# A change to a kernel

A Trainium2 kernel in raw Bass for eight cores. Each change is traced through the code before it is run; then its result is given, and at the end why.

## The inputs

From the reference program:

~~~python
kernel_name = 'mk_prb_d1_jaxref_r4_0fa56d'
~~~

The reference program's inputs, by name, type and shape, before any split over the cores:

~~~text
L0_attn_hidden_states: float32 [1, 2048, 512]
L0_attn_Wq: float32 [512, 512]
L0_attn_Wk: float32 [512, 512]
L0_attn_Wv: float32 [512, 512]
L0_attn_Wo: float32 [512, 512]
L0_attn_Wg1: float32 [16, 512]
L0_attn_Wg2: float32 [512, 16]
L0_attn_o_norm_weight: float32 [16]
L0_ffn_A: float32 [8, 64, 512]
L0_ffn_B: float32 [8, 512, 64]
L0_ffn_Wr: float32 [8, 512]
L0_ffn_br: float32 [8]
~~~

## The kernel

This version passes the check below. Parts that the changes do not touch are left out, as marked.

~~~python
from contextlib import ExitStack
import numpy as np
import concourse.bass as bass
from concourse import mybir
CORES = 8
P = 128
S = 2048
D = 512
NH = 32
HD = 16
HH = HD // 2
CH = 64
NCH = S // CH
TOPK = 4
NE = 8
RANK = 64
KT = D // P
ST = S // P
BW = 512
NB = S // BW
NQ = S // CORES
QT = NQ // P
VW = HD + 1
NPART = 3
SLOTS = 6
KR = SLOTS * HD
PART_ROWS = ((0, 3 * HD), (3 * HD, 5 * HD), (5 * HD, 6 * HD))
# ... lines 28 to 30 left out
NEG = -1e30
MASK = -float(2 ** 46)
SENT = 3.0e38
# ... lines 34 to 46 left out
NP_ = len(RUN0)
# ... lines 48 to 72 left out
PV_FIRST = {1, 2, 3, 4}
PV_LAST = {14, 15, 12, 11}
V_BANKS = (0, 1, 6)
W_MEAN = (6, 0)
# ... lines 77 to 89 stand in the diff
    if value > 0:
        eng.wait_ge(sem, value)
def loop_misc(h):
    uses = []
    if (h + 7) % HB == 0 and 2 <= (h + 7) // HB < NHB:
        uses.append(("gates", (h + 7) // HB))
    if 1 <= h + 1 < NH:
        uses.append(("max", h + 1))
# ... lines 98 to 104 stand in the diff
def misc_at(what, i):
    return MISC_USES.index((what, i))
def masks_at(h):
    return misc_at("masks", 0) if h < HB else misc_at("max", h - 2)
def rows_of(h):
    return (h, h + 2) if h and HB <= h + 2 < NH else (h,)
def build(nc, x, xt, xq, wqkv, wlr, wg2, wo, wa, wb, onorm, br, rope, ropeq, krows, cbias, fut, perm, identf, identb, tri,
          own, pick, sel, means, out):
    q_parts = nc.dram_tensor("q_parts", (NPART, NH, HD, NQ), BF16, kind="Internal").ap()
    k_parts = nc.dram_tensor("k_parts", (NPART, NH, HD, S), BF16, kind="Internal").ap()
    m_parts = nc.dram_tensor("m_parts", (NH, HD, NPART, NCH), BF16, kind="Internal").ap()
# ... lines 116 to 118 left out
    with ExitStack() as ctx:
# ... lines 120 to 123 left out
        ps = ctx.enter_context(nc.psum_tensor("ps", [P, 8, BW], F32))
# ... lines 125 to 138 left out
        idb = sb("idb", [P, P], BF16)
        tri_sb = sb("tri_sb", [P, CH], BF16)
        own_sb = sb("own_sb", [P, 2, P], BF16)
        cbias_sb = sb("cbias_sb", [P, QT, NCH], F32)
        fut_sb = sb("fut_sb", [P, QT, NCH], BF16)
        pick_sb = sb("pick_sb", [P, QT, NP_], F32)
# ... lines 145 to 148 left out
        qstack = sb("qstack", [P, NH, NQ], BF16)
        mstack = sb("mstack", [P, NH, NCH], BF16)
        maskq = sb("maskq", [P, NH, QT, NCH], BF16)
        raw = vall[:, 0:2 * KT * D].rearrange("p (w k n) -> p w k n", w=2, k=KT)
        tokens = qstack[:].rearrange("p h c -> p (h c)").bitcast(F32).rearrange("p (s t d) -> p s t d", s=2, d=D)
        x_sb, xt_sb = tokens[:, 0], tokens[:, 1]
        mean_sb = maskq[:].rearrange("p h t c -> p (h t c)").bitcast(F32)[:, 0:P]
        wq_sb = carve("A", KT * D).rearrange("p (k n) -> p k n", k=KT)
        prod = kstack[:].rearrange("p s c -> p (s c)").bitcast(F32).rearrange("p (s k c) -> p s k c", s=2, k=4)
        wa_sb = wq_sb
        rot = carve("A", 8 * BW).rearrange("p (s k c) -> p s k c", s=4, k=2)
        cs = carve("A", 4 * BW).rearrange("p (s k c) -> p s k c", s=2, k=2)
        csq = carve("A", 2 * NQ).rearrange("p (k c) -> p k c", k=2)
        parts = carve("A", 4 * NPART * BW).bitcast(BF16).rearrange("p (s k a c) -> p s k a c", s=4, k=2, a=NPART)
        wlr_sb = carve("A", KT * 24).rearrange("p (k n) -> p k n", k=KT)
        stats = carve("A", 4 * 6).rearrange("p (t k) -> p t k", t=4)
        mv = carve("A", 4 * 2).rearrange("p (t k) -> p t k", t=4)
        rstd = carve("A", NB * 4).rearrange("p (n t) -> p n t", n=NB)
# ... lines 167 to 170 left out
        lexp = carve("A", QT * NE).rearrange("p (t e) -> p t e", t=QT)
        lsum = carve("A", QT)
        br_sb = carve("A", NE)
        wg2_sb = carve("A", D)
        ew = sb("ew", [P, QT, NE], F32)
        ksum = sb("ksum", [P, 4, NCH], F32)
        kmT = csq.rearrange("p k c -> p (k c)")
        kmean = sb("kmean", [P, 4, NCH], F32)
        kmp = sb("kmp", [P, 4, NPART, NCH], BF16)
        perm_sb = sb("perm_sb", [P, NCH], F32)
# ... lines 181 to 203 left out
        wb_sb = carve("B", KT * D).rearrange("p (k n) -> p k n", k=KT)
# ... lines 205 to 216 left out
        ld_x = [sem(f"ld_x{i}") for i in range(NB)]
# ... lines 218 to 223 left out
        folded = sem("folded")
# ... lines 225 to 229 left out
        ld_ropeq = sem("ld_ropeq")
        ld_wq = sem("ld_wq")
        ld_small = sem("ld_small")
        ld_const = sem("ld_const")
        ld_rows = sem("ld_rows")
        ld_wb = sem("ld_wb")
        ld_res = sem("ld_res")
        ld_b = sem("ld_b")
        ld_gate = sem("ld_gate")
# ... lines 239 to 242 left out
        ln_step = sem("ln_step")
# ... lines 244 to 246 left out
        x_split = sem("x_split")
        xnq_ready = sem("xnq_ready")
        proj_done = sem("proj_done")
        proj_read = sem("proj_read")
# ... lines 251 to 257 left out
        st_part = [sem(f"st_part{i}") for i in range(4)]
# ... lines 259 to 262 left out
        rt_step = sem("rt_step")
        rt_exp = sem("rt_exp")
        ld_q = sem("ld_q")
# ... lines 266 to 281 left out
        hw_done = sem("hw_done")
# ... lines 283 to 287 left out
        h_done = sem("h_done")
# ... lines 289 to 323 left out
        def lowest(ops, eng, v):
            wd = unit_width(v)
            eng.wait_ge(mid_done, v + 1)
            wait(eng, lo_done, v)
            ops.tensor_tensor(parts[:, v % 4, :, 2, 0:wd], rot[:, v % 4, :, 0:wd], parts[:, v % 4, :, 1, 0:wd],
                              ALU.subtract).then_inc(lo_done, 1)
        def residual(ops, eng, v):
            w, g, n = UNITS[v]
            wd = unit_width(v)
            eng.wait_ge(hi_done, v + 1)
            wait(eng, ks_done, sum(1 for i in UNITS[:v + 1] if i[0]))
            wait(eng, res_done, v)
            ops.tensor_tensor(rot[:, v % 4, :, 0:wd], rot[:, v % 4, :, 0:wd], parts[:, v % 4, :, 0, 0:wd],
                              ALU.subtract).then_inc(res_done, 1)
        def masked(ops, eng, bt):
            eng.wait_ge(tk_step, 3 * bt + 3)
            mq = maskq[:, HB * bt:HB * bt + HB, :, :]
            ops.tensor_scalar(mq, ghit[:, :, :, 0:NCH], HIT, MASK, ALU.is_lt, ALU.mult).then_inc(mk_step, 1)
            eng.wait_ge(mk_step, bt + 1)
            ops.tensor_tensor(mq, mq, fut_sb[:].unsqueeze(1).broadcast_to((P, HB, QT, NCH)), ALU.add).then_inc(mask_ready, 1)
        @block.sync
        def _(sp):
            def load_x(b):
                sp.dma_start(x_sb, xr[:, 4 * b:4 * b + 4, :]).then_inc(ld_x[b], 16)
            def load_xt(b):
                sp.wait_ge(x_split, KT * b)
                sp.dma_start(xt_sb, xt[:, :, b * BW:(b + 1) * BW]).then_inc(ld_xt, 16)
            def load_rope(n):
                sp.dma_start(cs[:, n % 2], rope[:, :, n * BW:(n + 1) * BW]).then_inc(ld_rope[n % 2], 16)
            for k in range(KT):
                sp.dma_start(raw[:, 0, k, :], wqkv[1, :, k, :]).then_inc(ld_wk[k], 16)
            for k in range(KT):
                sp.dma_start(xt_sb[:, k, :], xt[:, k, 0:BW]).then_inc(ld_xt0[k], 16)
            sp.dma_start(raw[:, 1], wqkv[2]).then_inc(ld_wv, 16)
            load_x(0)
            sp.dma_start(idf[:], identf).then_inc(ld_id, 16)
# ... lines 360 to 376 stand in the diff
                    sp.dma_start(dst[r0:r1], src[a].unsqueeze(1).broadcast_to((HD, n) + tuple(src.shape[2:]))).then_inc(done, 16)
            def load_stack(h):
                load_parts(kstack[:, h % RING, :], k_parts[:, h], ld_stack[h % RING])
            def store_parts(u):
                w, g, n = UNITS[u]
                sp.wait_ge(lo_done, u + 1)
                wd = unit_width(u)
                dst = (q_parts, k_parts)[w]
                for half in range(2):
                    sp.dma_start(
# ... lines 387 to 438 stand in the diff
            sp.wait_ge(b_init, 1)
            sp.dma_start(xres, xqr).then_inc(ld_res, 16)
            for dst, src in ((sel_sb, sel), (means_sb, means), (onorm_sb, onorm), (wo_sb, wo)):
                sp.dma_start(dst, src).then_inc(ld_b, 16)
# ... lines 443 to 450 left out
        def _(pe):
# ... lines 452 to 461 left out
                    mm = pe.matmul(ps[:, W_MEAN[i], :], mean_sb, raw[:, i, k, :], start=(k == 0), stop=(k == KT - 1))
                mm.then_inc(w_mean, 1)
            def spread(n):
                if n == 0:
# ... lines 466 to 471 stand in the diff
                mm.then_inc(spread_done, 1)
            def turn_queries():
                pe.wait_ge(xq_ready, 1)
                for k in range(KT):
# ... lines 476 to 479 left out
            def project_first(u):
                for k in range(KT):
                    pe.wait_ge(wl_done, k + 1)
                    pe.wait_ge(x_split, k + 1)
                    for half in range(2):
                        m = 2 * UNITS[u][1] + half
# ... lines 486 to 488 left out
                mm.then_inc(proj_done, 1)
            def project_keys(u, half):
                w, g, n = UNITS[u]
                m = 2 * g + half
                if half == 0:
                    wait(pe, proj_read, u - 1)
                for k in range(KT):
                    if half == 0:
                        pe.wait_ge(wl_done, k + 1)
                        pe.wait_ge(x_split, KT * n + k + 1)
                    for a, b in ((wh, xh), (wl, xh), (wh, xl)):
                        mm = pe.matmul(pbank(u, half), a[:, 0, k, m * P:(m + 1) * P], b[:, n % 2, k, :],
                                       start=(k == 0 and a is wh and b is xh), stop=(k == KT - 1 and b is xl))
                if half == 1:
                    mm.then_inc(proj_done, 1)
            def project_queries(u):
                pe.wait_ge(ld_wq, 16)
                pe.wait_ge(xnq_ready, 1)
                wait(pe, proj_read, u - 1)
                for half in range(2):
                    m = 2 * UNITS[u][1] + half
                    for k in range(KT):
                        mm = pe.matmul(pbank(u, half), wq_sb[:, k, m * P:(m + 1) * P], xnq[:, k, :],
                                       start=(k == 0), stop=(k == KT - 1))
                mm.then_inc(proj_done, 1)
            def v_tile(t):
                n, at = t // 4, t % 4 * P
                if t == 0:
                    pe.wait_ge(wlv_done, 2)
                if V_BANKS[t % len(V_BANKS)] == ROW_BANK:
                    pe.wait_ge(folded, FOLDS_BEFORE_V[n])
                if t == V_BANKS.index(TURN_BANK):
                    pe.wait_ge(xnq_ready, 1)
                wait(pe, v_read, t + 1 - len(V_BANKS))
                for k in range(KT):
                    for a, b in ((xh, wh), (xh, wl), (xl, wh)):
                        mm = pe.matmul(ps[:, V_BANKS[t % len(V_BANKS)], :], a[:, n % 2, k, at:at + P], b[:, 1, k, :],
                                       start=(k == 0 and a is xh and b is wh), stop=(k == KT - 1 and a is xl))
                mm.then_inc(v_done, 1)
            def misc_free(what, i):
                wait(pe, misc_read, misc_at(what, i))
            def low_rank():
                pe.wait_ge(ld_small, 48)
                for k in range(KT):
                    mm = pe.matmul(MISC[0:24, 0:NQ], wlr_sb[:, k, :], xnq[:, k, :], start=(k == 0), stop=(k == KT - 1))
                mm.then_inc(misc_done, 1)
            def turn_logits():
                misc_free("logits", 0)
# ... lines 537 to 539 left out
            def gates(bt):
                misc_free("gates", bt)
                pe.wait_ge(ld_m, 96)
                for r in range(HB):
                    for t in range(QT):
                        h, at = HB * bt + r, (QT * r + t) * NCH
                        mm = pe.matmul(MISC[:, at:at + NCH], qstack[0:KR, h, t * P:(t + 1) * P], mstack[0:KR, h, :],
# ... lines 547 to 556 left out
            def max_rows(h):
# ... lines 558 to 561 left out
                for n, i in enumerate(heads):
                    for t in range(QT):
                        at = (QT * n + t) * P
                        mm = pe.transpose(MISCB[KR:P, at:at + P], maskq[:, i, t, :], idb[:], tile_position=(0, KR))
# ... lines 566 to 573 left out
            def piece(h, n):
                i = NP_ * h + n
                wait(pe, s1_read, i - 1)
                if n == 0:
                    pe.wait_ge(misc_read, masks_at(h) + 1)
                    pe.wait_ge(ld_stack[h % RING], 48 * (h // RING + 1))
                    if h == 0:
                        pe.wait_ge(ld_rows, 16)
                for quad in range(4):
                    q, r = (RUN0, RUN1)[quad // 2][n]
                    at, o = 32 * quad, S1[i % 2][32 * quad:32 * quad + 32, :]
                    key, q0 = KEYS[q][0] + BW * r, Q_AT[q] + 32 * (quad % 2)
                    mm = pe.matmul(o, qstack[0:P - 1, h, q0:q0 + 32], kstack[0:P - 1, h % RING, key:key + BW],
                                   start=True, stop=(r > 0), tile_position=(0, at))
                for quad in range(4):
                    at, o = 32 * quad, S1[i % 2][32 * quad:32 * quad + 32, :]
                    if (RUN0, RUN1)[quad // 2][n][1] == 0:
                        mm = pe.matmul(o[:, 0:CH], idb[:, at:at + 32], tri_sb[:], start=False, stop=True, tile_position=(0, at))
                mm.then_inc(s1_done, 1)
            def scores(h, g):
                i = NG * h + g
                wait(pe, exp_done, i - 1)
# ... lines 596 to 599 left out
                dst = s2_pair(i)
                for j in PV_ORDER[g]:
                    at, (q0, q1) = TILE_AT[j][1], q_range(j)
                    mm = pe.matmul(dst[:, at:at + q1 - q0], kstack[:, h % RING, j * P:(j + 1) * P], qstack[:, h, q0:q1],
                                   start=True, stop=(j > 1))
                    if j <= 1:
                        mm = pe.matmul(dst[:, at + P * j:at + P * j + P], idb[:], own_sb[:, j, :], start=False, stop=True)
                mm.then_inc(s2_done, 1)
            def values(h, g):
                i = NG * h + g
                pe.wait_ge(exp_done, i + 1)
                if g == 0:
                    wait(pe, pv_read, h)
# ... lines 613 to 617 left out
            def turn_means():
                pe.wait_ge(ks_done, 8)
                misc_free("km turned", 0)
                for i in range(4):
                    mm = pe.transpose(MISC[0:NCH, i * P:(i + 1) * P], ksum[:, i, :], idf[:])
                mm.then_inc(misc_done, 1)
            def order_means():
                misc_free("km ordered", 0)
                for i in range(4):
                    mm = pe.matmul(MISC[:, i * NCH:(i + 1) * NCH], kmT[0:NCH, i * P:(i + 1) * P], perm_sb[0:NCH, :],
                                   start=True, stop=True)
                mm.then_inc(misc_done, 1)
            def gate_factor():
                pe.wait_ge(proj_read, NU)
                pe.wait_ge(ld_gate, 32)
                for j in range(KT):
                    pe.matmul(ps[:, 2 + j // 2, (j % 2) * NQ:(j % 2 + 1) * NQ], wg2_sb[0:HD, j * P:(j + 1) * P], lr[0:HD, :],
                              start=True, stop=True).then_inc(g_done, 1)
            keep_busy(WARM_UP)
            weight_mean(0)
            project_first(0)
            weight_mean(1)
            project_keys(1, 0)
# ... lines 641 to 647 stand in the diff
                    project_keys(u, 1)
                    spread(n)
                    project_keys(u + 1, 0)
                    project_keys(u + 1, 1)
                if n < NB - 2:
# ... lines 653 to 672 stand in the diff
            def expert(t):
                if t == 0:
                    pe.wait_ge(sig_done, 2)
                    pe.wait_ge(xn_split, 1)
# ... lines 677 to 691 left out
            def expert_output(t, k):
                if t == 0 and k == 0:
                    pe.wait_ge(hm_done, 2)
                    pe.wait_ge(ld_wb, 16)
                mm = pe.matmul(ps[:, 4 + t, :], hm[:, k, t * P:(t + 1) * P], wb_sb[:, k, :], start=(k == 0), stop=(k == KT - 1))
# ... lines 697 to 700 left out
            pe.wait_ge(ld_q, 96)
            pe.wait_ge(ld_const, 16 * 6)
            gates(0)
            turn_hidden()
            gates(1)
# ... lines 706 to 710 left out
            piece(0, 0)
            piece(0, 1)
            expert_output(1, 1)
            piece(0, 2)
            piece(0, 3)
            expert_output(0, 2)
            piece(0, 4)
            piece(1, 0)
            expert_output(0, 3)
            piece(1, 1)
            max_rows(0)
            expert_output(1, 2)
            piece(1, 2)
            piece(1, 3)
            expert_output(1, 3)
            piece(1, 4)
# ... lines 727 to 757 left out
            for h in range(NH + 1):
# ... lines 759 to 761 left out
                for what, i in uses:
                    if what == "gates":
                        gates(i)
                if h + 2 < NH:
                    piece(h + 2, 0)
                if h >= 1:
                    values(h - 1, 1)
                if h + 2 < NH:
# ... lines 770 to 780 stand in the diff
                if h + 2 < NH:
                    piece(h + 2, 3)
                if h == NH - 2:
                    pe.wait_ge(s1_read, NP_ * NH)
# ... lines 785 to 789 left out
                if h + 2 < NH:
                    piece(h + 2, 4)
# ... lines 792 to 805 left out
        def _(act):
            def deviations(n):
                act.wait_ge(ln_step, 3 * n + 3)
                nc.scalar.activation(rstd[:, n, :], rstd[:, n, :], ACT.Sqrt).then_inc(ln_sqrt, 1)
# ... lines 810 to 820 left out
            def query_rows():
                act.wait_ge(tp_done, 1)
                turned = ps[:, TURN_BANK:TURN_BANK + 2, :].rearrange("p b (k c) -> p (b k) c", c=NQ)
                nc.scalar.copy(xnq[:, :, 0:CH], turned[:, :, CH:2 * CH])
                nc.scalar.copy(xnq[:, :, CH:2 * CH], turned[:, :, 0:CH])
                nc.scalar.copy(xnq[:, :, 2 * CH:NQ], turned[:, :, 2 * CH:NQ]).then_inc(xnq_ready, 1)
            def v_copy(t):
                if t == 0:
                    act.wait_ge(ones_set, 1)
                if t % 4 == 0:
                    act.wait_ge(ln_inv, t // 4 + 1)
                act.wait_ge(v_done, t + 1)
                nc.scalar.activation(v4[:, :, t, 0:HD], ps[:, V_BANKS[t % len(V_BANKS)], :].rearrange("p (h d) -> p h d", h=NH),
                                     ACT.Copy, scale=rstd[:, t // 4, t % 4:t % 4 + 1]).then_inc(v_read, 1)
            def high(u):
                wd = unit_width(u)
                act.wait_ge(rot_done, u + 1)
                if u >= 4:
                    act.wait_ge(st_part[u % 4], 32 * (u // 4))
                nc.scalar.copy(parts[:, u % 4, :, 0, 0:wd], rot[:, u % 4, :, 0:wd]).then_inc(hi_done, 1)
            def middle(u):
                wd = unit_width(u)
                act.wait_ge(res_done, u + 1)
                nc.scalar.copy(parts[:, u % 4, :, 1, 0:wd], rot[:, u % 4, :, 0:wd]).then_inc(mid_done, 1)
# ... lines 845 to 849 left out
            deviations(0)
# ... lines 851 to 857 left out
            v_copy(0)
            high(0)
            v_copy(1)
            high(1)
            middle(0)
            v_copy(2)
            deviations(1)
            middle(1)
            v_copy(3)
            for k in range(KT):
                token_high(2, k)
            high(2)
            v_copy(4)
            v_copy(5)
            high(3)
            deviations(2)
            v_copy(6)
            middle(2)
            v_copy(7)
            for k in range(KT):
# ... lines 878 to 908 stand in the diff
                nc.scalar.activation(sig[:, 2 * i:2 * i + 2, :].rearrange("p k c -> p (k c)"), ps[:, 2 + i, :],
                                     ACT.Sigmoid).then_inc(sig_done, 1)
            for t in range(13, ST):
                v_copy(t)
            act.wait_ge(b_init, 1)
            nc.scalar.activation(scratch, idf[:, 0:1], ACT.Exp)
            def first_mask_rows():
                act.wait_ge(misc_done, misc_at("masks", 0) + 1)
                nc.scalar.copy(qstack[KR:P, 0:HB, :].rearrange("p h c -> p (h c)"), MISCB[KR:P, :]).then_inc(misc_read, 1)
            def max_rows(h):
                act.wait_ge(misc_done, misc_at("max", h) + 1)
                heads = rows_of(h)
                nc.scalar.copy(qstack[KR:P, h:heads[-1] + 1:2, :],
# ... lines 922 to 934 left out
            def exponential(h, g):
                i = NG * h + g
                act.wait_ge(s2_done, i + 1)
                wait(act, pv_done, i - PROBS + 1)
                nc.scalar.activation(prob[:, i % PROBS, 0:WIDTH[g]], s2_pair(i)[:, 0:WIDTH[g]], ACT.Exp,
                                     scale=float(HD) ** -0.5).then_inc(exp_done, 1)
# ... lines 941 to 945 left out
            def merged_rows(bt):
                act.wait_ge(misc_done, misc_at("merge", bt) + 1)
                nc.scalar.activation(sq_at[bt], MISC[:, 0:NQ], ACT.Square).then_inc(sq_done, 1)
                wait(act, u_done, bt - 1)
                nc.scalar.copy(merged[:, bt % 2, :], MISC[:, 0:NQ]).then_inc(misc_read, 1)
            def roots(i):
                act.wait_ge(ms_turned, i + 1)
                quarters = slice(0, KT - 1) if i == 0 else slice(KT - 1, KT)
                turned = ps[:, i, NQ:2 * NQ].rearrange("p (t j n) -> p t j n", t=QT, n=32)
                nc.scalar.activation(norm.rearrange("p t (j n) -> p t j n", j=KT)[:, :, quarters, :],
                                     turned[:, :, quarters, 0:2 * HB], ACT.Sqrt).then_inc(sqrt_done, 1)
# ... lines 957 to 985 left out
        def _(dve):
# ... lines 987 to 993 left out
            def statistics(n):
                dve.wait_ge(ld_x[n], 16)
                for t in range(4):
                    cp = nc.vector.bn_stats(stats[:, t, :], x_sb[:, t, :])
                cp.then_inc(ln_step, 1)
                dve.wait_ge(ln_step, 3 * n + 1)
                for t in range(4):
                    cp = nc.vector.bn_aggr(mv[:, t, :], stats[:, t, :])
                cp.then_inc(ln_step, 1)
                dve.wait_ge(ln_step, 3 * n + 2)
                nc.vector.tensor_scalar(rstd[:, n, :], mv[:, :, 1], LN_EPS, None, ALU.add).then_inc(ln_step, 1)
            def inverse_deviations(n):
                dve.wait_ge(ln_sqrt, n + 1)
                nc.vector.reciprocal(rstd[:, n, :], rstd[:, n, :]).then_inc(ln_inv, 1)
# ... lines 1008 to 1013 left out
            def fold(n):
                dve.wait_ge(ld_rope[n % 2], 16 * (n // 2 + 1))
                dve.wait_ge(spread_done, n + 1)
                nc.vector.tensor_tensor(cs[:, n % 2], cs[:, n % 2], ps[:, ROW_BANK, :].unsqueeze(1).broadcast_to((P, 2, BW)),
                                        ALU.mult).then_inc(folded, 1)
            def route():
                nc.vector.memset(lg[:, :, NE:LP], SENT)
                nc.vector.memset(lmax8, SENT)
                dve.wait_ge(ld_small, 48)
                dve.wait_ge(misc_done, misc_at("logits", 0) + 1)
                nc.vector.tensor_tensor(
                    lg[:, :, 0:NE], MISC[:, 0:48].rearrange("p (t r) -> p t r", t=QT)[:, :, 16:16 + NE],
                    br_sb.unsqueeze(1).broadcast_to((P, QT, NE)), ALU.add).then_inc(misc_read, 1)
                dve.wait_ge(misc_read, misc_at("logits", 0) + 1)
                nc.vector.tensor_reduce(lmax8[:, :, 0:1], lg[:, :, 0:NE], AX.X, ALU.max).then_inc(rt_step, 1)
                dve.wait_ge(rt_step, 1)
                for t in range(QT):
                    cp = nc.vector.match_replace(lghit[:, t, :], lmax8[:, t, :], lg[:, t, :], HIT)
                cp.then_inc(rt_step, 1)
                nc.vector.tensor_tensor(lexp, lg[:, :, 0:NE], lmax8[:, :, 0:1].broadcast_to((P, QT, NE)),
                                        ALU.subtract).then_inc(rt_step, 1)
            def route_weight():
                dve.wait_ge(rt_exp, 1)
                nc.vector.tensor_reduce(lsum, lexp, AX.X, ALU.add).then_inc(rt_step, 1)
                dve.wait_ge(rt_step, 4)
                nc.vector.tensor_scalar(lsum, lsum, float(RANK), None, ALU.mult).then_inc(rt_step, 1)
                dve.wait_ge(rt_step, 5)
                nc.vector.reciprocal(lsum, lsum).then_inc(rt_step, 1)
                dve.wait_ge(rt_step, 6)
                nc.vector.scalar_tensor_tensor(out=ew[:], in0=lghit[:, :, 0:NE], scalar=HIT,
                                               in1=lsum.unsqueeze(2).broadcast_to((P, QT, NE)),
                                               op0=ALU.is_equal, op1=ALU.mult).then_inc(rt_step, 1)
# ... lines 1046 to 1048 left out
            def token_low(b, k):
                n = KT * b + k
                dve.wait_ge(xh_done, n + 1)
                nc.vector.tensor_tensor(xl[:, b % 2, k, :], xt_sb[:, k, :], xh[:, b % 2, k, :].bitcast(F32),
                                        ALU.subtract).then_inc(x_split, 1)
            def rotate(u):
                w, g, n = UNITS[u]
                wd = unit_width(u)
                if w:
                    dve.wait_ge(folded, n + 1)
                else:
                    dve.wait_ge(ld_ropeq, 16)
                dve.wait_ge(proj_done, u + 1)
                wait(dve, rot_done, u - 1)
                lo, hi = pbank(u, 0), pbank(u, 1)
                tab = cs[:, n % 2] if w else csq
# ... lines 1065 to 1069 left out
                nc.vector.tensor_tensor(pr[:, 3], hi, cos, ALU.mult).then_inc(proj_read, 1)
            def key_sums(v):
                w, g, n = UNITS[v]
                dve.wait_ge(rot_done, v + 1)
                nc.vector.tensor_reduce(ksum[:, 2 * g:2 * g + 2, 8 * n:8 * n + 8],
                                        rot[:, v % 4].rearrange("p a (c k) -> p a c k", k=CH), AX.X,
                                        ALU.add).then_inc(ks_done, 1)
# ... lines 1077 to 1083 left out
            statistics(0)
            inverse_deviations(0)
# ... lines 1086 to 1090 left out
            fold(0)
            rotate(0)
            rotate(1)
            key_sums(0)
            statistics(1)
            key_sums(1)
            inverse_deviations(1)
            for k in range(KT):
                token_low(2, k)
            fold(1)
            rotate(2)
            rotate(3)
            statistics(2)
            key_sums(2)
            key_sums(3)
            inverse_deviations(2)
            for k in range(KT):
# ... lines 1108 to 1129 stand in the diff
            dve.wait_ge(misc_read, misc_at("km ordered", 0) + 1)
            nc.vector.tensor_copy(kmp[:, :, 0, :], kmean[:]).then_inc(km_step, 1)
            dve.wait_ge(km_step, 1)
            nc.vector.tensor_tensor(kmean[:], kmean[:], kmp[:, :, 0, :], ALU.subtract).then_inc(km_step, 1)
            dve.wait_ge(km_step, 2)
            nc.vector.tensor_copy(kmp[:, :, 1, :], kmean[:]).then_inc(km_step, 1)
            dve.wait_ge(km_step, 3)
# ... lines 1137 to 1145 stand in the diff
            dve.wait_ge(ld_const, 16 * 6)
            def biased(bt):
                at = misc_at("gates", bt)
                dve.wait_ge(misc_done, at + 1)
                wait(dve, tk_step, 3 * bt)
                nc.vector.tensor_tensor(gate[:, :, :, 0:NCH], MISC[:, 0:HB * QT * NCH].rearrange("p (h t c) -> p h t c", h=HB, t=QT),
                                        cbias_sb[:].unsqueeze(1).broadcast_to((P, HB, QT, NCH)), ALU.add).then_inc(misc_read, 1)
            def largest(bt, r):
                if r == 0:
                    dve.wait_ge(misc_read, misc_at("gates", bt) + 1)
                for t in range(QT):
                    cp = nc.vector.max(top8[:, r, t, :], gate[:, r, t, 0:NCH])
                if r == HB - 1:
                    cp.then_inc(tk_step, 1)
            def chosen(bt, r):
                if r == 0:
# ... lines 1162 to 1164 left out
                    wait(dve, mk_step, bt)
# ... lines 1166 to 1169 left out
            def piece(h, n):
                i = NP_ * h + n
                dve.wait_ge(s1_done, i + 1)
                nc.vector.tensor_reduce(mxp[:, h % 2, n:n + 1], S1[i % 2], AX.X, ALU.max).then_inc(s1_read, 1)
            def maxima_own(h):
                dve.wait_ge(s1_read, NP_ * (h + 1))
                nc.vector.tensor_tensor(mxs, mxp[:, h % 2, :].unsqueeze(1).broadcast_to((P, QT, NP_)), pick_sb[:],
                                        ALU.add).then_inc(mx_step, 1)
            def maxima(h):
                dve.wait_ge(mx_step, h + 1)
                dve.wait_ge(misc_done, masks_at(h) + 1)
                nc.vector.tensor_reduce(maskq[:, h, :, NCH - 1:NCH], mxs, AX.X, ALU.max).then_inc(mx_ready, 1)
            def weigh(t):
                dve.wait_ge(h_done, t + 1)
                nc.vector.tensor_tensor(hw[:, t, :].rearrange("p (e r) -> p e r", e=NE),
                                        ps[:, 2 + t, :].rearrange("p (e r) -> p e r", e=NE),
                                        ew[:, t, :].unsqueeze(2).broadcast_to((P, NE, RANK)), ALU.mult).then_inc(hw_done, 1)
            weigh(0)
            weigh(1)
            for bt in range(2):
                biased(bt)
# ... lines 1191 to 1196 left out
            for n in range(NP_):
                piece(0, n)
            maxima_own(0)
            piece(1, 0)
            maxima(0)
            for n in range(1, NP_):
                piece(1, n)
            def inverse(i):
# ... lines 1205 to 1209 left out
                nc.vector.tensor_copy(wide[:, :, HD * at.start:HD * at.stop].rearrange("p t (n d) -> p t n d", d=HD),
                                      norm[:, :, at].unsqueeze(3).broadcast_to((P, QT, n, HD))).then_inc(norm_done, 1)
# ... lines 1212 to 1219 left out
            for h in range(NH + 1):
                if h + 2 < NH:
                    piece(h + 2, 0)
                if h + 1 < NH:
                    maxima_own(h + 1)
                if h + 2 < NH:
                    piece(h + 2, 1)
# ... lines 1227 to 1232 left out
                for n in range(2, NP_):
                    if h + 2 < NH:
                        piece(h + 2, n)
# ... lines 1236 to 1265 left out
        def _(pool):
# ... lines 1267 to 1274 left out
            nc.gpsimd.memset(v4[:, :, :, HD:VW], 1.0).then_inc(ones_set, 1)
            def rotation_sums(u):
                wd = unit_width(u)
                pool.wait_ge(proj_read, u + 1)
                wait(pool, lo_done, u - 3)
# ... lines 1280 to 1286 stand in the diff
                for v in (u, u + 1):
# ... lines 1288 to 1302 stand in the diff
            pool.wait_ge(ld_const, 16 * 6)
            masked(nc.gpsimd, pool, 1)
            pool.wait_ge(ld_res, 16)
            pool.wait_ge(e_read, QT)
# ... lines 1307 to 1334 left out
def kernel(L0_attn_hidden_states, L0_attn_Wq, L0_attn_Wk, L0_attn_Wv, L0_attn_Wo, L0_attn_Wg1, L0_attn_Wg2,
# ... lines 1336 to 1342 left out
    x = np.asarray(L0_attn_hidden_states).reshape(NCH, CH, D)
    halves = np.arange(D).reshape(2, 16, 2, HH).transpose(0, 2, 1, 3).reshape(-1)
    wqkv = np.stack([tiled(np.asarray(L0_attn_Wq).T[:, halves]), tiled(np.asarray(L0_attn_Wk).T[:, halves]),
                     tiled(np.asarray(L0_attn_Wv).T)])
    wlr = tiled(np.concatenate([np.asarray(L0_attn_Wg1).T, np.asarray(L0_ffn_Wr).T], axis=1))
    inv = (np.float32(1.0) / np.float32(10000.0) ** (np.arange(0, HD, 2, dtype=np.float32) / np.float32(HD))).astype(np.float32)
    after = np.arange(CH)[None, :] > np.arange(CH)[:, None]
    tri = np.tile(np.where(after, MASK, 0.0), (2, 1)).astype(bf)
    full, none, late = np.full((CH, CH), MASK), np.zeros((CH, CH)), np.where(after.T, MASK, 0.0)
    own = np.stack([np.block([[full, late], [late, none]]),
                    np.block([[late, full], [none, late]])], axis=1).astype(bf)
    pick = np.full((P, QT, NP_), -SENT, np.float32)
    for half, run in enumerate((RUN0, RUN1)):
        for t, names in enumerate(("CD", "BA")):
            for n, (q, _) in enumerate(run):
                if q in names:
                    pick[CH * half:CH * half + CH, t, n] = 0.0
# ... lines 1360 to 1362 left out
    for e in range(2):
        for r in range(4):
            sel[32 * r:32 * r + HD, e, HD * e:HD * e + HD] = np.eye(HD)
            sel[32 * r + HD, e, HD - HD * e:2 * HD - HD * e] = 1.0
            means[32 * r + HD * e:32 * r + HD * e + HD, e, 2 * r + e] = 1.0 / HD
            means[32 * r + HD - HD * e, e, 2 * r + e] = RMS_EPS
            onorm[32 * r + HD * e:32 * r + HD * e + HD, e] = np.asarray(L0_attn_o_norm_weight).reshape(HD)
    rows = np.arange(D).reshape(KT, 2, HB, HD).transpose(0, 2, 1, 3).reshape(-1)
    shared = {
        "wqkv": wqkv, "wlr": wlr, "wg2": np.ascontiguousarray(np.asarray(L0_attn_Wg2).T[:, rows]),
        "wo": tiled(np.asarray(L0_attn_Wo).T[rows]), "wa": tiled(np.asarray(L0_ffn_A).reshape(NE * RANK, D).T),
        "wb": tiled(np.asarray(L0_ffn_B).transpose(0, 2, 1).reshape(NE * RANK, D)),
        "onorm": onorm, "br": np.asarray(L0_ffn_br),
        "identf": np.eye(P, dtype=np.float32), "identb": np.eye(P).astype(bf), "tri": tri, "own": own, "pick": pick,
# ... lines 1377 to 1383 left out
    for c in range(CORES):
# ... lines 1385 to 1387 left out
        gates = [n for n in range(NCH) if n != d] + [d]
# ... lines 1389 to 1391 left out
        cbias = np.where(future, NEG, np.where(ids == tok[:, :, None], -NEG, 0.0)).astype(np.float32)
# ... lines 1393 to 1411 left out
~~~

## The check

Each version is built for the chip and then run in the instruction-level simulator with its race detector on. The run must end, and the outputs must be finite and agree with the reference within bounds. A version can fail by a data race, a semaphore race, a deadlock, NaN or inf, wrong values, a read of memory that it has not written, or a refusal by the build. The simulator fills memory that was never written with NaN and refuses most reads of bytes that still belong to an earlier tile. The race detector takes semaphore waits and drains, with what follows from them, as order. Queue order serves between TensorE's matmuls and transposes, except in the row-tile case below; on another engine it does not order a compute instruction's write after an earlier compute instruction's read, whatever the distance. It also counts as data races, when nothing orders them, two engines on one PSUM bank and 32-partition quadrant, reads included; two matmuls from different row tiles of one tiling mode into one bank and quadrant; and two Pool instructions in which different Q7 cores both read or both write the same 16 partitions, the cores being counted from each operand's start partition. A wait on an engine's compute instruction covers its earlier compute instructions. Most reads of SBUF or PSUM bytes last written under another tensor's name are refused, padding included.

## Change 1, to the kernel above

~~~diff
--- before.py
+++ after.py
@@ -77,13 +77,11 @@
 ROW_BANK = 1
 TURN_BANK = 6
 WARM_UP = 16
-UNITS = [(1, g, n) for n in range(3) for g in range(2)] + [(0, 0, 0), (0, 1, 0)] + [(1, g, 3) for g in range(2)]
+UNITS = [(1, g, n) for n in range(NB) for g in range(2)] + [(0, 0, 0), (0, 1, 0)]
 NU = len(UNITS)
 def first_unit(n):
     return UNITS.index((1, 0, n))
 FOLDS_BEFORE_V = (1, 2, 4, 4)
-DVE_RES = (NU - 2, NU - 1)
-DVE_LOW = (NU - 1,)
 def unit_width(u):
     return BW if UNITS[u][0] else NQ
 def wait(eng, sem, value):
@@ -98,7 +96,7 @@
     if h >= HB and h % HB == 0:
         uses.append(("merge", h // HB - 1))
     return uses
-MISC_USES = [("low rank", 0), ("logits", 0), ("km turned", 0), ("km ordered", 0), ("gates", 0), ("gates", 1), ("masks", 0),
+MISC_USES = [("low rank", 0), ("km turned", 0), ("km ordered", 0), ("logits", 0), ("gates", 0), ("gates", 1), ("masks", 0),
              ("max", 0)]
 for _h in range(NH + 1):
     MISC_USES += loop_misc(_h)
@@ -360,17 +358,20 @@
             load_rope(0)
             load_xt(1)
             load_rope(1)
-            def load_queries_side():
-                sp.dma_start(wq_sb, wqkv[0]).then_inc(ld_wq, 16)
-                sp.dma_start(csq, ropeq).then_inc(ld_ropeq, 16)
-                sp.dma_start(wlr_sb, wlr).then_inc(ld_small, 16)
-                sp.dma_start(br_sb, br.partition_broadcast(P)).then_inc(ld_small, 16)
-                sp.dma_start(perm_sb[0:NCH, :], perm).then_inc(ld_small, 16)
-                sp.dma_start(wg2_sb[0:HD, :], wg2).then_inc(ld_gate, 16)
+            sp.dma_start(wlr_sb, wlr).then_inc(ld_small, 16)
+            sp.dma_start(br_sb, br.partition_broadcast(P)).then_inc(ld_small, 16)
+            sp.dma_start(perm_sb[0:NCH, :], perm).then_inc(ld_small, 16)
+            sp.dma_start(wg2_sb[0:HD, :], wg2).then_inc(ld_gate, 16)
+            load_xt(2)
             sp.wait_ge(tp_done, 1)
             load_x(1)
-            load_queries_side()
-            load_xt(2)
+            sp.dma_start(wq_sb, wqkv[0]).then_inc(ld_wq, 16)
+            sp.dma_start(csq, ropeq).then_inc(ld_ropeq, 16)
+            for dst, src in ((idb[:], identb), (tri_sb[:], tri), (own_sb[:], own), (cbias_sb[:], cbias),
+                             (fut_sb[:], fut), (pick_sb[:], pick)):
+                sp.dma_start(dst, src).then_inc(ld_const, 16)
+            sp.wait_ge(proj_read, first_unit(0) + 2)
+            load_rope(2)
             def load_parts(dst, src, done):
                 for a, (r0, r1) in enumerate(PART_ROWS):
                     n = (r1 - r0) // HD
@@ -387,52 +388,42 @@
                         dst[:, 16 * g:16 * g + 16].rearrange("a h (d two) c -> two (h d) a c", two=2)
                         [half][:, :, n * BW:n * BW + wd],
                         parts[:, u % 4, half, :, 0:wd]).then_inc(st_part[u % 4], 16)
-            store_parts(0)
+            load_xt(3)
             sp.wait_ge(ln_step, 3 * 2)
             load_x(2)
-            sp.wait_ge(proj_read, first_unit(0) + 2)
-            load_rope(2)
+            store_parts(0)
             store_parts(1)
-            load_xt(3)
             sp.wait_ge(ln_step, 3 * 3)
             load_x(3)
             sp.wait_ge(proj_read, first_unit(1) + 2)
             load_rope(3)
-            store_parts(2)
-            for dst, src in ((idb[:], identb), (tri_sb[:], tri), (own_sb[:], own), (cbias_sb[:], cbias),
-                             (fut_sb[:], fut), (pick_sb[:], pick)):
-                sp.dma_start(dst, src).then_inc(ld_const, 16)
-            for u in range(3, 6):
+            for u in range(2, 6):
                 store_parts(u)
-            sp.wait_ge(proj_done, 8)
+            sp.wait_ge(proj_done, NU)
             sp.dma_start(wa_sb, wa).then_inc(ld_gate, 16)
-            for u in (6, 7):
-                store_parts(u)
-            sp.wait_ge(x_split, NB * KT)
-            sp.wait_ge(ln_step, 3 * NB)
-            for s in (2, 3):
-                sp.wait_ge(st_part[s], 64)
-            for r0, r1 in PART_ROWS:
-                n = (r1 - r0) // HD
-                for a in range(n):
-                    sp.dma_start(qstack[r0 + a:r1:n, :, :], q_parts[a].rearrange("h d c -> d h c")).then_inc(ld_q, 16)
             sp.wait_ge(rot_done, NU)
             sp.dma_start(kstack[KR:P, :, :], krows.unsqueeze(1).broadcast_to((NCH, RING, S))).then_inc(ld_rows, 16)
-            store_parts(NU - 2)
             sp.wait_ge(km_step, 5)
             for g in range(2):
                 sp.dma_start(m_parts[16 * g:16 * g + 16].rearrange("h (d two) a c -> (h d) two (a c)", two=2),
                              kmp[:, 2 * g:2 * g + 2, :, :].rearrange("p i a c -> p i (a c)")).then_inc(st_km, 16)
-            store_parts(NU - 1)
+            for u in range(6, NU):
+                store_parts(u)
             sp.wait_ge(st_km, 32)
             for a, (r0, r1) in enumerate(PART_ROWS):
                 n = (r1 - r0) // HD
                 for i in range(n):
                     sp.dma_start(mstack[r0 + i:r1:n, :, :], m_parts[:, :, a, :].rearrange("h d c -> d h c")).then_inc(ld_m, 16)
+            sp.wait_ge(x_split, NB * KT)
+            sp.wait_ge(ln_step, 3 * NB)
             for s in range(4):
                 sp.wait_ge(st_part[s], 32 * len(range(s, NU, 4)))
+            for r0, r1 in PART_ROWS:
+                n = (r1 - r0) // HD
+                for a in range(n):
+                    sp.dma_start(qstack[r0 + a:r1:n, :, :], q_parts[a].rearrange("h d c -> d h c")).then_inc(ld_q, 16)
+            sp.dma_start(wb_sb, wb).then_inc(ld_wb, 16)
             load_stack(0)
-            sp.dma_start(wb_sb, wb).then_inc(ld_wb, 16)
             for h in range(1, RING):
                 load_stack(h)
             sp.wait_ge(misc_done, misc_at("km ordered", 0) + 1)
@@ -466,6 +457,7 @@
                     pe.wait_ge(ld_id, 16)
                 pe.wait_ge(ln_inv, n + 1)
                 wait(pe, v_read, (0, 4, 8, 8)[n])
+                wait(pe, folded, n)
                 for t in range(4):
                     mm = pe.matmul(ps[:, ROW_BANK, t * P:(t + 1) * P], rstd[:, n, t:t + 1].broadcast_to((P, P)), idf[:],
                                    start=True, stop=True)
@@ -641,7 +633,7 @@
             project_keys(1, 1)
             spread(0)
             turn_queries()
-            for n in range(NB - 1):
+            for n in range(NB):
                 if n:
                     u = first_unit(n)
                     project_keys(u, 0)
@@ -653,20 +645,15 @@
                     for t in range(4 * n, 4 * n + 4):
                         v_tile(t)
             low_rank()
-            project_queries(6)
-            project_queries(7)
+            project_queries(NU - 2)
+            project_queries(NU - 1)
+            turn_means()
+            v_tile(8)
+            order_means()
+            v_tile(9)
             turn_logits()
-            project_keys(NU - 2, 0)
-            project_keys(NU - 2, 1)
-            spread(NB - 1)
-            project_keys(NU - 1, 0)
-            project_keys(NU - 1, 1)
-            for t in range(8, 11):
+            for t in range(10, 13):
                 v_tile(t)
-            turn_means()
-            v_tile(11)
-            order_means()
-            v_tile(12)
             gate_factor()
             for t in range(13, ST):
                 v_tile(t)
@@ -770,11 +757,11 @@
                     piece(h + 2, 1)
                 if h >= 1:
                     values(h - 1, 2)
-                if h + 2 < NH:
-                    piece(h + 2, 2)
                 if h < NH:
                     scores(h, 1)
                     scores(h, 2)
+                if h + 2 < NH:
+                    piece(h + 2, 2)
                 for what, i in uses:
                     if what == "max":
                         max_rows(i)
@@ -878,31 +865,32 @@
                 token_high(3, k)
             middle(3)
             high(4)
+            deviations(3)
+            middle(4)
+            high(5)
+            middle(5)
             act.wait_ge(misc_done, misc_at("low rank", 0) + 1)
             nc.scalar.copy(lr[0:24, :], MISC[0:24, 0:NQ]).then_inc(misc_read, 1)
-            deviations(3)
-            high(5)
-            middle(4)
-            middle(5)
-            act.wait_ge(rt_step, 3)
-            nc.scalar.activation(lexp, lexp, ACT.Exp).then_inc(rt_exp, 1)
             high(6)
             high(7)
             middle(6)
-            middle(7)
             high(8)
-            v_copy(8)
-            v_copy(9)
-            middle(8)
-            high(9)
-            v_copy(10)
+            act.wait_ge(proj_read, NU)
             act.wait_ge(misc_done, misc_at("km turned", 0) + 1)
             nc.scalar.copy(kmT[0:NCH, :], MISC[0:NCH, :]).then_inc(misc_read, 1)
+            high(9)
+            v_copy(8)
+            middle(7)
+            middle(8)
+            v_copy(9)
             middle(9)
-            v_copy(11)
             act.wait_ge(ld_gate, 32)
             nc.scalar.copy(xnh, xnq[:]).then_inc(xn_high, 1)
+            v_copy(10)
+            v_copy(11)
             nc.scalar.copy(wah, wa_sb).then_inc(wa_high, 1)
+            act.wait_ge(rt_step, 3)
+            nc.scalar.activation(lexp, lexp, ACT.Exp).then_inc(rt_exp, 1)
             v_copy(12)
             for i in range(2):
                 act.wait_ge(g_done, 2 * i + 2)
@@ -1108,22 +1096,18 @@
                 token_low(3, k)
             fold(2)
             rotate(4)
+            statistics(3)
             key_sums(4)
             rotate(5)
-            statistics(3)
+            inverse_deviations(3)
+            fold(3)
             rotate(6)
-            inverse_deviations(3)
             key_sums(5)
             rotate(7)
-            route()
-            route_weight()
-            fold(3)
+            key_sums(6)
             rotate(8)
+            key_sums(7)
             rotate(9)
-            key_sums(8)
-            key_sums(9)
-            residual(nc.vector, dve, 8)
-            residual(nc.vector, dve, 9)
             dve.wait_ge(misc_done, misc_at("km ordered", 0) + 1)
             nc.vector.tensor_scalar(kmean[:], MISC[:, 0:4 * NCH].rearrange("p (i c) -> p i c", i=4), 1.0 / CH, None,
                                     ALU.mult).then_inc(misc_read, 1)
@@ -1137,9 +1121,14 @@
             nc.vector.tensor_tensor(kmean[:], kmean[:], kmp[:, :, 1, :], ALU.subtract).then_inc(km_step, 1)
             dve.wait_ge(km_step, 4)
             nc.vector.tensor_copy(kmp[:, :, 2, :], kmean[:]).then_inc(km_step, 1)
+            residual(nc.vector, dve, NU - 2)
+            residual(nc.vector, dve, NU - 1)
+            route()
+            lowest(nc.vector, dve, NU - 2)
             lowest(nc.vector, dve, NU - 1)
             dve.wait_ge(xn_high, 1)
             nc.vector.tensor_tensor(xnl, xnq[:], xnh.bitcast(F32), ALU.subtract).then_inc(xn_split, 1)
+            route_weight()
             dve.wait_ge(lo_done, NU)
             dve.sem_inc(b_init, 1)
             nc.vector.memset(gate[:, :, :, NCH:GW], SENT)
@@ -1280,7 +1269,7 @@
                 pr = prod[:, u % 2, :, 0:wd]
                 nc.gpsimd.tensor_tensor(rot[:, u % 4, 0, 0:wd], pr[:, 0], pr[:, 1], ALU.subtract)
                 nc.gpsimd.tensor_tensor(rot[:, u % 4, 1, 0:wd], pr[:, 2], pr[:, 3], ALU.add).then_inc(rot_done, 1)
-            for n in range(NB - 1):
+            for n in range(2):
                 u = first_unit(n)
                 rotation_sums(u)
                 rotation_sums(u + 1)
@@ -1288,15 +1277,20 @@
                     residual(nc.gpsimd, pool, v)
                 for v in (u, u + 1):
                     lowest(nc.gpsimd, pool, v)
+            rotation_sums(4)
+            residual(nc.gpsimd, pool, 4)
+            rotation_sums(5)
+            lowest(nc.gpsimd, pool, 4)
+            residual(nc.gpsimd, pool, 5)
             rotation_sums(6)
+            lowest(nc.gpsimd, pool, 5)
             rotation_sums(7)
-            for v in (6, 7):
-                residual(nc.gpsimd, pool, v)
-            for v in (6, 7):
-                lowest(nc.gpsimd, pool, v)
+            residual(nc.gpsimd, pool, 6)
             rotation_sums(8)
             rotation_sums(9)
-            lowest(nc.gpsimd, pool, 8)
+            residual(nc.gpsimd, pool, 7)
+            lowest(nc.gpsimd, pool, 6)
+            lowest(nc.gpsimd, pool, 7)
             pool.wait_ge(wa_high, 1)
             for k in range(KT):
                 nc.gpsimd.tensor_tensor(wal[:, k, :], wa_sb[:, k, :], wah[:, k, :].bitcast(F32), ALU.subtract).then_inc(wa_split, 1)
~~~

### Trace

1. Hunks in order.
- `UNITS`: keys become u=0..7 and queries u=8,9. `DVE_RES` and `DVE_LOW` go.
- `MISC_USES`: low rank 0, km turned 1, km ordered 2, logits 3.
- SP: small loads and constants move earlier; `load_xt`, `load_rope` and the stores are reordered; the q loads follow all stores; wb precedes `load_stack(0)`.
- PE: `spread` waits for `folded`; the projection, mean and v tile order changes (`proj_*`, `x_split`, banks 0, 1, 6, MISC); `piece(h+2,2)` follows `scores`.
- ACT: order of high/middle/v_copy, the kmT copy, xnh, wah and lexp.
- DVE: key_sums(6),(7); residual(8),(9) and lowest(8),(9) after the kmp steps; route late.
- Pool: units 4..7 interleaved, without lowest(8).

2. PE projections. `wait(pe, proj_read, u - 1)` for u=2 asks 1, for u=6 asks 5, for u=9 asks 8. `proj_read` 8 means units up to 7 are read, so the unit two back is finished. `pbank` is left out, but this alternation is the distance the wait already supports. Keys u=6 ask `x_split` 13..16, block 3. Unit 7 skips that wait, yet follows unit 6 on PE.

3. Is ROW_BANK overwritten early? `spread(3)` waits `ln_inv` 4, `v_read` 8 and `folded` 3. The last v tile in bank 1 is t=7, read by v_copy(7), and fold(2) is covered by `folded` 3. v_tile(10) uses bank 1 and waits `folded` 4. `spread(n)` now also has `wait(pe, folded, n)`.

4. Does SP block a producer it needs? `load_xt(2)` asks `x_split` 8, from block 1 splits, which precede statistics(1) and so do not need `load_x(1)` (the DVE lines just before `fold(0)` are left out; block 1 can only be split there, as block 2 comes next). `load_xt(3)` asks 12: token_low(2) follows inverse_deviations(1), which needs x(1), issued already. `load_x(2)` asks `ln_step` 6, `load_x(3)` 9. Rope(2) asks `proj_read` 2 and rope(3) 4, covering the rotates that read those `cs` slots. store_parts(0) now sits behind `load_xt(3)`; its first dependent is high(4), after token_high(3), so nothing earlier waits for it.

5. Middle trips on the four engines. statistics(3) needs ld_x[3], issued after `ln_step` 9. key_sums(4) gives `ks_done` 5 and Pool residual(4) passes. rotate(5) gives `proj_read` 6 for rotation_sums(5). ACT deviations(3) needs `ln_step` 12, then middle(4) gives `mid_done` 5 for lowest(4). fold(3) needs spread(3), which needs inverse_deviations(3), placed before it. rotate(6) needs `rot_done` 5, before Pool's residual(5) wait; residual(5) needs `ks_done` 6, from key_sums(5) after rotate(6). No cycle.

6. Last trips. high(6) and high(7) ask st_part[2], st_part[3] ≥ 32, stores 2 and 3. high(8) asks st_part[0] ≥ 64, store 4 (`lo_done` 5). high(9) asks st_part[1] ≥ 64, store 5 (`lo_done` 6). All four come before SP's `sp.wait_ge(proj_done, NU)`. rotation_sums(8) asks `lo_done` 5 and (9) asks 6; lowest(5) stands after rotation_sums(6). rotate(8) asks `rot_done` 7, rotate(9) asks 8. residual(7) asks `ks_done` 8, from key_sums(7) before rotate(9). The chain closes.

7. Are the rot slots safe? rotation_sums(8) writes slot 0 with `lo_done` ≥ 5, so unit 4 is past high, middle and lowest. residual(8) on DVE asks `ks_done` 8, `hi_done` 9, `res_done` 8; lowest(8) asks `mid_done` 9 and `lo_done` 8, from Pool lowest(7). residual(9) needs high(9), which precedes middle(8) on ACT. The counter order is kept across Pool and DVE.

8. MISC. Reads: ACT lr 1, ACT kmT 2, DVE kmean 3, DVE logits 4. PE order is low_rank, turn_means, order_means, turn_logits, with frees 1, 2, 3. turn_means waits `ks_done` 8; lr is covered by `misc_read` 3. gates(0) waits 4. The indices match the execution order.

9. kmT is `csq`. Does ACT overwrite it while rotate(8) or (9) reads? `act.wait_ge(proj_read, NU)` is 10, incremented by rotate(9)'s last instruction. This line closes it. That wait is reachable: rotate(9) needs rotation_sums(7) and project_queries(9).

10. End of the prologue. DVE waits for km ordered: order_means needs v_tile(8), whose `v_read` 6 is long met. route needs turn_logits after v_tile(9), `v_read` 7. v_tile(11) asks 9 and v_tile(12) asks 10. ACT's `rt_step` 3 wait follows xnh, so DVE's `xn_high` wait before route_weight is met; route_weight then gets `rt_exp`. wa overwrites wq after `proj_done` 10, the query projections' end. `ld_gate` 32 needs only that load and wg2.

11. Is xnh written under live v tile inputs? It now precedes v_copy(10) and (11). Its carve is left out; wah stays after v_copy(11). Nothing printed shows an overlap.

12. Does B storage race with route_weight? Its last reads of lghit and lsum come after lowest(9), so neither `lo_done` NU nor wb's store waits cover them, whereas before they did. Those scratches are carved from A between `rstd` and `wg2_sb`. Both neighbours are read by v_copy(13..15) and gate_factor with no order against `b_init` or the wb load, so the wb load and the loads behind `b_init` appear not to reach there. The carve offsets are left out.

13. Early loads. idb, tri_sb, own_sb, cbias_sb, fut_sb, pick_sb and perm_sb are own tensors read after `ld_const` 96 or `ld_small` 48. wlr, br and wg2 are carved in A and no longer wait for `tp_done`; no printed earlier user shares them. The q loads into `qstack`, over the token buffers, still wait `x_split` 16 and `ln_step` 12, and now all st_part.

14. Main loop. scores(h,2) asks `exp_done` 3h+1 if NG is 3; exponentials depend on PE values already issued up to (h-1,2). They do not need piece(h+2,2). DVE and PE keep the piece order, and max_rows(h+1) needs head h+1's pieces and the first two of head h+2, which PE issues before scores(h,1). With h=0 the values are skipped; for h ≥ 30 the pieces are. No cycle.

15. The forecast is a pass. The riskiest new access is kmT over `csq`, closed by `act.wait_ge(proj_read, NU)`. The residual risk is a hidden carve overlap at xnh or the late route_weight, which would be a data race.

Verdict before the run: it passes the check (chance of passing: 77 in 100).

### Result

The version failed with a data race.

~~~text
RaceCondition: Single-core race (core 0)
READ(ew) without proper synchronization with prior op WRITE(ew) which is DVE instruction #143, but this READ is only synchronized with DVE instructions through #142.
Prior Instruction I-4705 : DVE TensorScalarPtr wait:S[rt_step]>=6 out=[dt.float32@ew_set:[[16, 128], [1, 16]]] in=[dt.float32@arena_set+15022:[[15750, 128], [15, 2], [1, 8]], 200000000000000000000000000000000000000, dt.float32@arena_set+15084:[[15750, 128], [1, 2], [0, 8]]] op0=AluOpType.is_equal reverse0=False op1=AluOpType.mult reverse1=False apply_transpose=False is_tensor_scalar_addr=False is_scalar_tensor_tensor=True is_tensor_tensor_scan=False negate_second_output=False  update:S[rt_step]++1
Current Instruction I-4711 : DVE TensorTensor wait:S[h_done]>=1 out=[dt.float32@arena_set+5120:[[15750, 128], [1, 512]]] in=[dt.float32@ps_set+1024:[[4096, 128], [1, 512]], dt.float32@ew_set:[[16, 128], [1, 8], [0, 64]]] op=AluOpType.mult  update:S[hw_done]++1
~~~

## Trying a fix

DVE instruction #143, the `scalar_tensor_tensor` that ends `route_weight()`, writes `ew` after `rt_step` >= 6. `weigh(0)` reads `ew` after `h_done` >= 1 only and is ordered through #142. `route()` raises `rt_step` three times and `route_weight()` four, so the write's own count is 7, and no printed line waits for it. Before the change later DVE work, such as `lowest(NU - 1)` under `lo_done`, stood behind it and its waits covered it. The change put `route_weight()` after that and after the `xn_split` instruction. Step 12 looked at its reads, not at `ew`. A repair can supply a wait for 7 before `weigh(0)`. Placed before `b_init`, it also finishes the reads of `lghit` and `lsum` before that release.

~~~diff
--- before.py
+++ after.py
@@ -1130,4 +1130,5 @@
             nc.vector.tensor_tensor(xnl, xnq[:], xnh.bitcast(F32), ALU.subtract).then_inc(xn_split, 1)
             route_weight()
+            dve.wait_ge(rt_step, 7)
             dve.wait_ge(lo_done, NU)
             dve.sem_inc(b_init, 1)
~~~

The count 7 arrives with the write of `ew` itself, so `weigh(0)`, `weigh(1)` and everything released by `b_init` come after it. No cycle is added: DVE already waits for `rt_step` 6 there, and the seventh increment needs nothing else. The late `route_weight()` stays. The remaining risk is a second race that the first hid, in the wb load over scratch or in the reordered main loop; the traced waits make that less likely than a pass. Chance of passing: 83 in 100.

The patched version passed the check.

The check passed, so waiting for the last `rt_step` count orders `ew` before `weigh`. This is a cure, though the patched version was not run on a chip. The count 7 itself was not required: a wait before `weigh(0)` for the increment of a later DVE compute instruction would cover the write too. The patch gives up letting `b_init` and the `gate` memset start before that write ends; a wait inside `weigh` would keep that. No run shows that the release itself needed the `lghit` and `lsum` reads finished.

## Why change 1 failed

A later DVE read needs a wait that covers the DVE write, or an explicit drain. The rule comes from the check and the message: queue order on DVE does not serve. In the passing kernel `route_weight()` stood before `fold(3)`, so the later `km_step` waits already covered it. `dve.sem_inc(b_init, 1)` is no completion count of the write.

On a chip (not run), the Trainium skill's VectorE page says DRAIN makes no same-engine read-after-write safe. It also says one intervening DVE op removed the measured staleness. The `gate` memset intervenes here, so the objection is likely the checker's only.

The trace in hindsight. Step 12 saw that `lo_done` NU does not cover the end of the late `route_weight`, but asked only whether B storage overlaps "lghit and lsum". The function's output was never followed to its reader. Step 10 stopped in the same way, at "route_weight then gets `rt_exp`", without asking who waits for the function's end.

`weigh` is printed with `ew[:, t, :]` as an operand and a single `h_done` wait. Asking which wait had covered `ew` before the move leads to `km_step` and `xn_split`, both now ahead of `route_weight`.

Step 15 tied the residual race risk to a hidden carve overlap, while `ew` is a tensor of its own. The patched version leaves the layout feared in steps 11 and 12 as it was and drew no report on it.

The MISC counts in step 8 hold. Step 2 says that unit 7 skips the `x_split` wait, which is false: `project_keys(7, 0)` has `half == 0` and waits for 13 to 16 as unit 6 does. That slip did not affect the forecast.

To carry over. When a block moves on an engine other than TensorE, list each tensor it writes and find a wait or an explicit drain that covers that write before each reader. Waits that used to follow the block may now precede it, and queue order does not replace them in this check.
